# A change to a kernel

A Trainium2 kernel in raw Bass. Each change is traced through the code before it is run; then its result is given, and at the end why.

## The inputs

The reference program's inputs, by name, type and shape:

~~~text
L0_attn_tokens: float32 [1, 2048, 128]
L0_attn_wq: float32 [8, 128, 64]
L0_attn_wk: float32 [8, 128, 64]
L0_attn_wv: float32 [8, 128, 64]
L0_attn_wo: float32 [8, 64, 128]
L0_attn_w_lr: float32 [128, 2]
L0_attn_w_target: float32 [128, 128]
L0_attn_w_gates: float32 [128, 8]
L0_attn_rms_w: float32 [128]
L0_ffn_Wg: float32 [128, 16]
L0_ffn_W1: float32 [16, 128, 256]
L0_ffn_b1: float32 [16, 256]
L0_ffn_W11: float32 [16, 128, 256]
L0_ffn_b11: float32 [16, 256]
L0_ffn_W2: float32 [16, 256, 128]
L0_ffn_b2: float32 [16, 128]
L0_ffn_Ws1: float32 [128, 512]
L0_ffn_bs1: float32 [512]
L0_ffn_Ws11: float32 [128, 512]
L0_ffn_bs11: float32 [512]
L0_ffn_Ws2: float32 [512, 128]
L0_ffn_bs2: float32 [128]
~~~

## The kernel

This version passes the check below. Parts that the changes do not touch are left out, as marked.

~~~python
import concourse.bass as bass
from concourse import mybir
from contextlib import ExitStack
def attention_moe_layer(nc, tokens, wq, wk, wv, wo, w_gates, rms_w, Wg, W1, b1, W11, b11, W2, b2,
                        Ws1, bs1, Ws11, bs11, Ws2, bs2, out):
    f32, f32r, bf16 = mybir.dt.float32, mybir.dt.float32r, mybir.dt.bfloat16
    i32, u32 = mybir.dt.int32, mybir.dt.uint32
    ALU, ACT, X = mybir.AluOpType, mybir.ActivationFunctionType, mybir.AxisListType.X
    P = 128
    N, D = tokens.shape[1], tokens.shape[2]
    HEADS, DH = wq.shape[0], wq.shape[2]
    E, H = W1.shape[0], W1.shape[2]
    HS = Ws1.shape[1]
    NT = N // P
    PAIRS = HEADS // 2
    BANK = 512
    BT = BANK // P
    NC = N // BANK
    TOPK = 2
    UP = 2 * H
    HB = H // P
    SB = HS // P
    SLOT_TILES = TOPK * N // P + E
    SLOTS = SLOT_TILES * P
    ROUND = 4
    ROUNDS = SLOT_TILES // ROUND + 1
    IDS = 8
    RMS_EPS = 2.0 ** -23
    LN_EPS = 1e-5
    SCALE = DH ** -0.5
    MASKED = -1e30
    ORDER = list(range(0, NT, 2)) + list(reversed(range(1, NT, 2)))
    chunks = [[(c, min(BANK, (t + 1) * P - c * BANK)) for c in range(t // BT + 1)] for t in ORDER]
    QK_FILLS = 4 * NC
    V_FILLS = NC
    GROUPS = 2 * sum(len(c) for c in chunks)
    FILLS = QK_FILLS + V_FILLS + GROUPS
    RING = 4
    first = {}
    for s in range(NT):
        for h in range(2):
            first[s, h] = 2 * sum(len(c) for c in chunks[:s]) + h * len(chunks[s])
    def first_fill(s, h):
        return QK_FILLS + V_FILLS + first[s, h]
    def group_end(s, h):
        return first[s, h] + len(chunks[s])
    def step_units(s):
        units = []
        if s < NT:
            units += [("scores", s, h, c, w) for h in range(2) for c, w in chunks[s]]
        stages = [units]
        if 1 <= s <= NT:
            stages.append([("turn", s - 1, h, c, w) for h in range(2) for c, w in chunks[s - 1]])
        if 2 <= s < NT + 2:
            stages.append([("times_v", s - 2, 0, c, w) for c, w in chunks[s - 2]])
        if s >= 3:
            stages.append([("times_wo", s - 3, 0, 0, 0)])
        return spread(stages)
    def spread(stages):
        placed = [((i + 0.5) / len(u), k, x) for k, u in enumerate(stages) for i, x in enumerate(u)]
        return [x for _, _, x in sorted(placed, key=lambda y: y[:2])]
    STEPS = [x for s in range(NT) for x in step_units(s)]
    DRAIN = [step_units(s) for s in range(NT, NT + 3)]
    PROJECT = [("project", n, 0, 0, 0) for n in range(QK_FILLS + V_FILLS)]
    share = -(-QK_FILLS // len(DRAIN))
    DRAIN_PROJECT = [x for k, u in enumerate(DRAIN)
                     for x in spread([u, PROJECT[:QK_FILLS][k * share:(k + 1) * share]])] + PROJECT[QK_FILLS:]
    DRAIN = [x for u in DRAIN for x in u]
    ctx = ExitStack()
    with ctx:
        def sb(name, shape, dt, stack=ctx):
            return stack.enter_context(nc.sbuf_tensor(name, shape, dt))
        def sem(name):
            return ctx.enter_context(nc.semaphore(name))
        x_acc = sb("x_acc", [P, NT, D], f32)
        ws_up = sb("ws_up", [P, 2, HS], f32)
        ws_down = sb("ws_down", [P, SB, D], f32)
        wq_sb = sb("wq_sb", [P, HEADS, DH], f32)
        wk_sb = sb("wk_sb", [P, HEADS, DH], f32)
# ... lines 80 to 97 left out
        ones_b = sb("ones_b", [P, P], bf16)
        tri_b = sb("tri_b", [P, P], bf16)
        attn = ExitStack()
        tT = sb("tT", [P, N], f32, attn)
        q_hl = [sb(f"q_hl{h}", [P, N], f32r, attn) for h in range(2)]
        k_h = [sb(f"k_h{h}", [P, N], f32r, attn) for h in range(2)]
        k_l = [sb(f"k_l{h}", [P, N], f32r, attn) for h in range(2)]
        v_sb = sb("v_sb", [P, NT, P], f32, attn)
        probs = [[sb(f"probs{b}{h}", [P, N], f32, attn) for h in range(2)] for b in range(2)]
        xn = probs[0][0][:, :].rearrange("p (n d) -> p n d", d=D)
        probsT = [[sb(f"probsT{b}{h}", [P, NT, P], f32, attn) for h in range(2)] for b in range(2)]
        wqk_d = sb("wqk_d", [P, 4, 2, DH], f32, attn)
        wo_p = sb("wo_p", [P, D], f32, attn)
        outT = [[sb(f"outT{b}{h}", [P, P], f32, attn) for h in range(2)] for b in range(2)]
        gate1 = sb("gate1", [P, NT, HEADS], f32, attn)
        cmax = sb("cmax", [P, 2, NC], f32, attn)
        nmax = sb("nmax", [P, 2 * NT], f32, attn)
        rsum = sb("rsum", [P, 2 * NT], f32, attn)
        rden = sb("rden", [P, 2, 2], f32, attn)
# ... lines 117 to 128 left out
        routed = sb("routed", [P, NT * E], bf16, moe)
        rank = sb("rank", [P, NT, E], f32, moe)
        before = sb("before", [P, NT + 1, E], f32, moe)
# ... lines 132 to 149 left out
        rows = sb("rows", [P, TOPK, NT, D + 1], f32, moe)
# ... lines 151 to 157 left out
        y_sb = sb("y_sb", [P, 2, D], f32, moe)
        yg = sb("yg", [P, TOPK, NT, D], f32, moe)
        moe.close()
        x_sorted = nc.dram_tensor("x_sorted", (SLOTS, D + 1), f32, kind="Internal").ap()
        y_rows = nc.dram_tensor("y_rows", (TOPK * N + SLOTS, D), f32, kind="Internal").ap()
        def bank(name):
            return ctx.enter_context(nc.psum_tensor(name, [P, BANK], f32))
        ps_s = [bank(f"ps_s{i}") for i in range(RING)]
        ps_t = [bank(f"ps_t{i}") for i in range(2)]
        ps_pv = bank("ps_pv")
        ps_wo = bank("ps_wo")
        x_in, w_in, wo_in, gw_in = sem("x_in"), sem("w_in"), sem("wo_in"), sem("gw_in")
        moe_in, shw_in, bias_in, brow_in = sem("moe_in"), sem("shw_in"), sem("bias_in"), sem("brow_in")
        out_done = sem("out_done")
        zero_set, zfill, consts, ident_set = sem("zero_set"), sem("zfill"), sem("consts"), sem("ident_set")
        pool_step = sem("pool_step")
        dve_step, act_step = sem("dve_step"), sem("act_step")
        bias_split = sem("bias_split")
        ms_ready, std_ready, xn_ready, xnT_ready, tT_ready = (sem(n) for n in (
            "ms_ready", "std_ready", "xn_ready", "xnT_ready", "tT_ready"))
        z_ready, ez_ready, gate_ready = sem("z_ready"), sem("ez_ready"), sem("gate_ready")
        pair_w, pair_wo = sem("pair_w"), sem("pair_wo")
        fill, freed, high = sem("fill"), sem("freed"), sem("high")
        row_max, exp_done = sem("row_max"), sem("exp_done")
        turned, moved0, moved1 = sem("turned"), sem("moved0"), sem("moved1")
        pv_done, out_ready, wo_done, acc_done = sem("pv_done"), sem("out_ready"), sem("wo_done"), sem("acc_done")
        loop_step = sem("loop_step")
        var_ready, ln_std, x1_ready = sem("var_ready"), sem("ln_std"), sem("x1_ready")
        x1T_psum, x1T_ready = sem("x1T_psum"), sem("x1T_ready")
        lg_psum, lg_ready, gexp = sem("lg_psum"), sem("lg_ready"), sem("gexp")
        routed_ready, count_psum, slots_ready, expert_ready = (sem(n) for n in (
            "routed_ready", "count_psum", "slots_ready", "expert_ready"))
# ... lines 190 to 198 left out
        hidT_psum, hidT_ready, down_e, y_ready = (sem(n) for n in (
            "hidT_psum", "hidT_ready", "down_e", "y_ready"))
        fin_var, fin_std, fin_ready = sem("fin_var"), sem("fin_std"), sem("fin_ready")
        def loaded(n, b):
            return (n + (2 - b)) * 8
        def expert_slots(engine, slot):
            slot(0, -1, up=False, turn_hidden=False, down=False)
            slot(0, 0, turn_hidden=False, down=False)
            slot(0, 1, down=False)
            slot(0, 2)
            slot(0, 3)
            with engine.Fori(1, ROUNDS - 2) as r:
                for j in range(ROUND):
                    slot(r, j)
            slot(ROUNDS - 2, 0)
            slot(ROUNDS - 2, 1)
            slot(ROUNDS - 2, 2)
            slot(ROUNDS - 2, 3, turn_next=False)
            slot(ROUNDS - 1, 0, up=False, turn_next=False)
            slot(ROUNDS - 1, 1, up=False, turn_next=False, turn_hidden=False)
        ONE = 1
        block = ctx.enter_context(nc.Block())
        @block.sync
        def _(sp):
            for s in (wo_done, pv_done, turned, freed, moved0, moved1, out_ready, acc_done):
                sp.sem_inc(s, ONE)
            sp.dma_start(x_acc[:, :, :], tokens[0].rearrange("(n p) d -> p n d", p=P)).then_inc(x_in, 16)
            sp.dma_start(rmsw[:, :], rms_w.rearrange("(p a) -> p a", a=1)).then_inc(gw_in, 16)
            sp.dma_start(wgate_sb[:, :], w_gates).then_inc(gw_in, 16)
            sp.dma_start(wr_sb[:, :], Wg).then_inc(gw_in, 16)
            sp.dma_start(wq_sb[:, :, :], wq.rearrange("h d e -> d h e")).then_inc(w_in, 16)
            sp.dma_start(wk_sb[:, :, :], wk.rearrange("h d e -> d h e")).then_inc(w_in, 16)
            sp.dma_start(wv_sb[:, :].rearrange("d (h e) -> d h e", h=HEADS),
                         wv.rearrange("h d e -> d h e")).then_inc(w_in, 16)
# ... lines 233 to 237 left out
                sp.dma_start(bs_col[:, 0, :], bs1.rearrange("(m p) -> p m", p=P)).then_inc(shw_in, 16)
                sp.dma_start(bs_col[:, 1, :], bs11.rearrange("(m p) -> p m", p=P)).then_inc(shw_in, 16)
            sp.dma_start(bs2_all[:, :], bs2.rearrange("(a d) -> a d", a=1).to_broadcast([P, D])).then_inc(shw_in, 16)
            sp.dma_start(ws_up[:, 0, :], Ws1).then_inc(shw_in, 16)
            sp.dma_start(ws_up[:, 1, :], Ws11).then_inc(shw_in, 16)
            sp.dma_start(ws_down[:, :, :], Ws2.rearrange("(m p) d -> p m d", p=P)).then_inc(shw_in, 16)
            sp.wait_ge(zero_set, 2)
            view = x_sorted.rearrange("(g n p) d -> g p n d", p=P, n=BT)
            for g in range(SLOT_TILES // BT):
                sp.dma_start(view[g, :, :, 0:D], zeros[:, :].rearrange("p (n d) -> p n d", d=D)).then_inc(zfill, 16)
            with nc.allow_non_contiguous_dma("one number of each row, 24 KB"):
                sp.dma_start(x_sorted.rearrange("(n p) d -> p n d", p=P)[:, :, D].bitcast(i32),
                             empty_row[:, :]).then_inc(zfill, 16)
            sp.wait_ge(bias_split, 1)
            for k in range(3):
                sp.dma_start(bias_rows[k:k + 1, :].rearrange("a (e n) -> a e n", e=E),
                             bias_s[:, k, :]).then_inc(brow_in, 16)
            sp.wait_ge(acc_done, ONE + PAIRS * NT)
            sp.dma_start(w_up[:, :, 0:H], W1.rearrange("e d h -> d e h")).then_inc(moe_in, 16)
            sp.dma_start(w_up[:, :, H:], W11.rearrange("e d h -> d e h")).then_inc(moe_in, 16)
# ... lines 258 to 261 left out
            with sp.Fori(1, SLOT_TILES // 2) as i:
                for b in range(2):
                    sp.wait_ge(xgT_psum, i * 2 + (b - 1))
                    sp.wait_ge(row_noted, i * 2 + (b - 1))
                    sp.dma_start(xg[:, b, :], x_sorted[bass.ds(i * (2 * P) + b * P, P), :]).then_inc(xg_in[b], 16)
            for b in range(2):
                sp.wait_ge(y_out[b], 16 * (SLOT_TILES // 2))
# ... lines 269 to 279 left out
        def _(pool):
            nc.gpsimd.memset(ident[:, :], 0.0).then_inc(pool_step, 1)
            nc.gpsimd.memset(mask_b[:, :], 0.0).then_inc(pool_step, 1)
            nc.gpsimd.memset(tri_b[:, :], 1.0).then_inc(pool_step, 1)
            nc.gpsimd.memset(ones_b[:, :], 1.0).then_inc(consts, 1)
            nc.gpsimd.memset(ones3[:, :], 1.0).then_inc(consts, 1)
            nc.gpsimd.memset(zeros[:, :], 0.0).then_inc(zero_set, 1)
            for b in range(2):
                for h in range(2):
                    nc.gpsimd.memset(outT[b][h][:, :], 0.0).then_inc(consts, 1)
            nc.gpsimd.memset(ident_b[:, :], 0.0).then_inc(pool_step, 1)
            nc.gpsimd.iota(empty_row[:, :], pattern=[[P, SLOT_TILES]], base=TOPK * N,
                           channel_multiplier=1).then_inc(zero_set, 1)
# ... lines 293 to 298 left out
                                    fill=MASKED, base=0, pattern=[[-1, P]], channel_multiplier=1).then_inc(consts, 1)
            nc.gpsimd.affine_select(out=tri_b[:, :], in_=tri_b[:, :], compare_op=ALU.is_gt, fill=0.0,
                                    base=0, pattern=[[1, P]], channel_multiplier=-1).then_inc(consts, 1)
            pool.wait_ge(w_in, 48)
            pool.wait_ge(wo_in, 16)
            def project_weights(p):
                for n, w in enumerate((wq_sb, wk_sb)):
                    for a in range(2):
                        nc.gpsimd.tensor_copy(wqk_d[:, 2 * n:2 * n + 2, a, :],
                                              w[:, bass.ds(p * 2, 2), :]).then_inc(pair_w, 1)
            def out_weights(p):
                nc.gpsimd.tensor_copy(wo_p[:, :], wo_sb[:, bass.ds(p, 1), :]
                                      .rearrange("d a e -> d (a e)")).then_inc(pair_wo, 1)
            project_weights(0)
            out_weights(0)
            with pool.Fori(1, PAIRS) as p:
                pool.wait_ge(fill, (p - 1) * FILLS + QK_FILLS)
                project_weights(p)
                pool.wait_ge(wo_done, p * NT + ONE)
                out_weights(p)
            pool.wait_ge(acc_done, ONE + PAIRS * NT)
            nc.gpsimd.iota(ie[:, :, :], pattern=[[0, NT], [1, E]], base=0, channel_multiplier=0,
                           allow_small_or_imprecise_dtypes=True).then_inc(pool_step, 1)
            nc.gpsimd.iota(it[:, :, :, :], pattern=[[ROUND, ROUNDS], [1, IDS], [0, E]], base=-2, channel_multiplier=0,
                           allow_small_or_imprecise_dtypes=True).then_inc(pool_step, 1)
            nc.gpsimd.iota(rows[:, :, :, D].bitcast(i32), pattern=[[N, TOPK], [P, NT]], base=0,
                           channel_multiplier=1).then_inc(pool_step, 1)
# ... lines 326 to 334 left out
            def send(n, b):
                pool.wait_ge(row_noted, n + 1)
                nc.gpsimd.tensor_copy(row_now[:, b:b + 1], row_all[:, bass.ds(n, 1)]).then_inc(row_set, 1)
                pool.wait_ge(row_set, n + 1)
                pool.wait_ge(y_ready, n + 1)
                pool.sem_inc(sent, 1)
                nc.gpsimd.indirect_dma_start(
                    out=y_rows, out_offset=bass.IndirectOffsetOnAxis(ap=row_now[:, b:b + 1], axis=0),
                    in_=y_sb[:, b, :], in_offset=None).then_inc(y_out[b], 16)
            for b in range(2):
                send(b, b)
# ... lines 346 to 350 left out
        def _(act):
# ... lines 352 to 354 left out
            nc.scalar.activation(gate1[:, :, :].rearrange("p n h -> p (n h)"), ps_t[0][:, 0:NT * HEADS], ACT.Exp,
                                 scale=-1.0).then_inc(ez_ready, 1)
            def project(p, n):
                if n < QK_FILLS:
                    w, c = n // NC, n % NC
                    act.wait_ge(fill, p * FILLS + (n + 1))
                    dst = q_hl[w] if w < 2 else k_h[w - 2]
                    nc.scalar.activation(dst[:, c * BANK:(c + 1) * BANK], ps_s[n % RING][:, :],
                                         ACT.Copy).then_inc(high, 1)
            for _, n, *_ in PROJECT:
                project(0, n)
            with act.Fori(0, PAIRS) as p:
                def exps(s, h):
                    w = (ORDER[s] + 1) * P
                    row = slice(2 * s + h, 2 * s + h + 1)
                    act.wait_ge(row_max, p * (2 * NT) + (2 * s + h + 1))
                    nc.scalar.activation(probs[s % 2][h][:, 0:w], probs[s % 2][h][:, 0:w], ACT.Exp,
                                         bias=nmax[:, row], scale=SCALE,
                                         accum_out=rsum[:, row]).then_inc(exp_done, 1)
                def move(s, h, c, w):
                    g = first[s, h] + c
                    if g % 2 == 0:
                        if s >= 2:
                            act.wait_ge(pv_done, p * NT + (ONE + s - 1))
                        act.wait_ge(turned, p * GROUPS + (ONE + g + 1))
                        nc.scalar.activation(
                            probsT[s % 2][h][:, c * BT:c * BT + w // P, :].rearrange("p n i -> p (n i)"),
                            ps_t[0][:, 0:w], ACT.Copy).then_inc(moved0, 1)
                def unload(s):
                    act.wait_ge(pv_done, p * NT + (ONE + s + 1))
                    act.wait_ge(wo_done, p * NT + (ONE + max(s - 1, 0)))
                    for h in range(2):
                        rows = slice(h * DH, (h + 1) * DH)
                        nc.scalar.activation(outT[s % 2][h][rows, :], ps_pv[rows, 0:P], ACT.Copy).then_inc(out_ready, 1)
                def run(units):
                    for stage, s, h, c, w in units:
                        if stage == "project":
                            project((p + 1).with_bounds(max_val=PAIRS - 1), s)
                        elif stage == "scores" and (c, w) == chunks[s][-1]:
                            exps(s, h)
                        elif stage == "turn":
                            move(s, h, c, w)
                        elif stage == "times_v" and (c, w) == chunks[s][-1]:
                            unload(s)
# ... lines 399 to 405 left out
            act.wait_ge(x1_ready, NT)
            nc.scalar.activation(rows[:, 1, :, 0:D], rows[:, 0, :, 0:D], ACT.Copy).then_inc(rows_ready, 1)
            act.wait_ge(gexp, 1)
            nc.scalar.activation(gat[:, 1, :], gat[:, 0, :], ACT.Exp).then_inc(gexp, 1)
# ... lines 410 to 418 left out
            def expert_slot(r, j, up=True, turn_next=True, turn_hidden=True, down=True):
                n, b, o = r * ROUND + j, j % 2, 1 - j % 2
                if up:
                    act.wait_ge(up_e, n + 1)
                    nc.scalar.activation(sil[:, b, :], ps_s[b][:, 0:H], ACT.Silu).then_inc(sil_e, 1)
                if turn_next:
                    act.wait_ge(xgT_psum, n + 2)
                    nc.scalar.activation(xgT[:, o, :], ps_t[o][:, 0:P], ACT.Copy).then_inc(xgT_ready, 1)
                if down:
                    if not isinstance(n, int) or n >= 4:
                        act.wait_ge(y_out[b], loaded(n - 4, b))
                    act.wait_ge(down_e, n - 1)
                    nc.scalar.activation(y_sb[:, b, :], (ps_pv, ps_wo)[b][:, 0:D], ACT.Copy).then_inc(y_ready, 1)
            expert_slots(act, expert_slot)
            for c in range(NC):
                cols = slice(c * BT, (c + 1) * BT)
                act.wait_ge(fin_var, c + 1)
                nc.scalar.activation(rstd[:, 0, cols], rstd[:, 1, cols], ACT.Sqrt).then_inc(fin_std, 1)
        @block.vector
        def _(dve):
            steps = [0]
            def link(ins):
                steps[0] += 1
                ins.then_inc(dve_step, 1)
                dve.wait_ge(dve_step, steps[0])
            dve.wait_ge(x_in, 16)
            for t in range(NT):
                ins = nc.vector.tensor_tensor_reduce(out=xn[:, t, :], in0=x_acc[:, t, :], in1=x_acc[:, t, :],
                                                     scale=1.0 / D, scalar=RMS_EPS, op0=ALU.mult, op1=ALU.add,
                                                     accum_out=stat[:, 0, t:t + 1])
            ins.then_inc(ms_ready, 1)
            dve.wait_ge(bias_in, 48)
            link(nc.vector.tensor_copy(bias_s[:, 0, :], bias_e[:, :]))
# ... lines 452 to 465 left out
            dve.wait_ge(ez_ready, 1)
            nc.vector.tensor_scalar(gate1[:, :, :], gate1[:, :, :], 1.0, None, ALU.add).then_inc(gate_ready, 1)
            dve.wait_ge(gate_ready, 1)
            dve.wait_ge(consts, 8)
            def project(p, n):
                w, c = n // NC, n % NC
                cols = slice(c * BANK, (c + 1) * BANK)
                if n >= QK_FILLS:
                    dve.wait_ge(fill, p * FILLS + (n + 1))
                    dve.wait_ge(pv_done, p * NT + ONE)
                    ins = nc.vector.tensor_copy(v_sb[:, c * BT:(c + 1) * BT, :].rearrange("p n e -> p (n e)"),
                                                ps_s[n % RING][:, :])
                else:
                    dve.wait_ge(high, p * QK_FILLS + (n + 1))
                    if w < 2:
                        ins = nc.vector.tensor_tensor(q_hl[w][DH:, cols], ps_s[n % RING][DH:, :],
                                                      q_hl[w][DH:, cols].bitcast(f32), ALU.subtract)
                    else:
                        ins = nc.vector.tensor_tensor(k_l[w - 2][:, cols], ps_s[n % RING][:, :],
                                                      k_h[w - 2][:, cols].bitcast(f32), ALU.subtract)
                ins.then_inc(freed, 1)
            for _, n, *_ in PROJECT:
                project(0, n)
            LINKS = 5 * NT
            with dve.Fori(0, PAIRS) as p:
                count = [0]
                def link_in(ins):
                    count[0] += 1
                    ins.then_inc(loop_step, 1)
                    dve.wait_ge(loop_step, p * LINKS + count[0])
                def scores(s, h, c, w):
                    n = first_fill(s, h) + c
                    if c == 0 and s >= 2:
                        dve.wait_ge(turned, p * GROUPS + (ONE + group_end(s - 2, h)))
                    dve.wait_ge(fill, p * FILLS + (n + 1))
                    nc.vector.tensor_scalar(
                        probs[s % 2][h][:, c * BANK:c * BANK + w], ps_s[n % RING][:, 0:w], 1.0, None,
                        ALU.mult, ALU.max, accum_out=cmax[:, h, c:c + 1]).then_inc(freed, 1)
                    if c == len(chunks[s]) - 1:
                        row = slice(2 * s + h, 2 * s + h + 1)
                        dve.wait_ge(freed, p * FILLS + (ONE + n + 1))
                        link_in(nc.vector.tensor_reduce(nmax[:, row], cmax[:, h, 0:c + 1], X, ALU.max, negate=True))
                        nc.vector.tensor_scalar(nmax[:, row], nmax[:, row], SCALE, None, ALU.mult).then_inc(row_max, 1)
                def move(s, h, c, w):
                    g = first[s, h] + c
                    if g % 2 == 1:
                        if s >= 2:
                            dve.wait_ge(pv_done, p * NT + (ONE + s - 1))
                        dve.wait_ge(turned, p * GROUPS + (ONE + g + 1))
                        nc.vector.tensor_copy(
                            probsT[s % 2][h][:, c * BT:c * BT + w // P, :].rearrange("p n i -> p (n i)"),
                            ps_t[1][:, 0:w]).then_inc(moved1, 1)
                def add(s):
                    t = ORDER[s]
                    dve.wait_ge(exp_done, p * (2 * NT) + (2 * s + 2))
                    r = rden[:, s % 2, :]
                    link_in(nc.vector.tensor_tensor(r, rsum[:, 2 * s:2 * s + 2],
                                                    gate1[:, t, bass.ds(p * 2, 2)], ALU.mult))
                    link_in(nc.vector.reciprocal(r, r))
                    dve.wait_ge(wo_done, p * NT + (ONE + s + 1))
                    link_in(nc.vector.scalar_tensor_tensor(
                        out=x_acc[:, t, :], in0=ps_wo[:, 0:D], scalar=rden[:, s % 2, 0:1], in1=x_acc[:, t, :],
                        op0=ALU.mult, op1=ALU.add))
                    nc.vector.scalar_tensor_tensor(
                        out=x_acc[:, t, :], in0=ps_wo[:, D:2 * D], scalar=rden[:, s % 2, 1:2], in1=x_acc[:, t, :],
                        op0=ALU.mult, op1=ALU.add).then_inc(acc_done, 1)
                def run(units):
                    for stage, s, h, c, w in units:
                        if stage == "project":
                            project((p + 1).with_bounds(max_val=PAIRS - 1), s)
                        elif stage == "scores":
                            scores(s, h, c, w)
                        elif stage == "turn":
                            move(s, h, c, w)
                        elif stage == "times_wo":
                            add(s)
# ... lines 542 to 550 left out
            def statistics(src, tiles):
                for t in tiles:
                    ins = nc.vector.bn_stats(bn[:, t, :], src(t))
                link(ins)
                for t in tiles:
                    ins = nc.vector.bn_aggr(mv[:, t, :], bn[:, t, :])
                link(ins)
# ... lines 558 to 565 left out
            for c in range(NC):
                dve.wait_ge(x1T_psum, c + 1)
                nc.vector.tensor_copy(xT[:, c * BANK:(c + 1) * BANK], ps_s[c][:, :]).then_inc(x1T_ready, 1)
            dve.wait_ge(lg_psum, 1)
            link(nc.vector.tensor_copy(logits[:, :, :].rearrange("p n e -> p (n e)"), ps_t[0][:, 0:NT * E]))
# ... lines 571 to 584 left out
            nc.vector.tensor_tensor(routed[:, :].rearrange("p (n e) -> p n e", e=E), hot[:, 0], hot[:, 1],
                                    ALU.add).then_inc(routed_ready, 1)
            nc.vector.tensor_tensor(gat[:, 0, :], top8[:, :, 1], top8[:, :, 0], ALU.subtract).then_inc(gexp, 1)
            dve.wait_ge(count_psum, 1)
            link(nc.vector.tensor_copy(rank[:, :, :].rearrange("p n e -> p (n e)"), ps_t[1][:, 0:NT * E]))
            link(nc.vector.memset(before[:, 0, :], 0.0))
            for t in range(NT):
                link(nc.vector.tensor_tensor(before[:, t + 1, :], before[:, t, :],
                                             ps_pv[:, t * E:(t + 1) * E], ALU.add))
            link(nc.vector.tensor_scalar(tiles_a[:, :], before[:, NT, :], float(P - 1), None, ALU.add))
            link(nc.vector.tensor_copy(cnt_i[:, :], tiles_a[:, :]))
            link(nc.vector.tensor_scalar(cnt_i[:, :], cnt_i[:, :], P.bit_length() - 1, None,
                                         ALU.logical_shift_right))
            link(nc.vector.tensor_copy(tiles_n[:, :], cnt_i[:, :]))
            link(nc.vector.tensor_copy(tiles_a[:, :], tiles_n[:, :]))
# ... lines 600 to 626 left out
            def shared_add(c):
                dve.wait_ge(down_s, c + 1)
                sh = shared[:, c * BT:(c + 1) * BT, :].rearrange("p n d -> p (n d)")
                nc.vector.tensor_tensor(sh, ps_t[c % 2][:, :], sh, ALU.add).then_inc(shared_done, 1)
# ... lines 631 to 642 left out
            def expert_slot(r, j, up=True, turn_next=True, turn_hidden=True, down=True):
                n, b, o = r * ROUND + j, j % 2, 1 - j % 2
                if turn_hidden:
                    dve.wait_ge(hidT_psum, n)
                    nc.vector.tensor_copy(hidT[:, o, :], ps_s[2 + o][:, 0:H]).then_inc(hidT_ready, 1)
                if turn_next:
                    dve.wait_ge(xg_in[o], loaded(n + 1, o))
                    nc.vector.tensor_copy(row_all[:, bass.ds(n + 1, 1)],
                                          xg[:, o, D:D + 1].bitcast(i32)).then_inc(row_noted, 1)
                if up:
                    dve.wait_ge(sil_e, n + 1)
                    nc.vector.tensor_tensor(hid[:, b, :], ps_s[b][:, H:UP], sil[:, b, :], ALU.mult).then_inc(hid_e, 1)
# ... lines 655 to 673 left out
        def _(pe):
            def turn(dst, src):
                return nc.tensor.transpose(dst, src, ident[:, :])
            pe.wait_ge(ident_set, 1)
            for c in range(NC):
                pe.wait_ge(xn_ready, BT * (c + 1))
                for j in range(BT):
                    mm = turn(ps_s[c][:, j * P:(j + 1) * P], xn[:, c * BT + j, :])
                mm.then_inc(xnT_ready, 1)
            pe.wait_ge(gw_in, 48)
            pe.wait_ge(tT_ready, NC)
            for t in range(NT):
                mm = nc.tensor.matmul(ps_t[0][:, t * HEADS:(t + 1) * HEADS], tT[:, t * P:(t + 1) * P],
                                      wgate_sb[:, :], start=True, stop=True)
            mm.then_inc(z_ready, 1)
            pe.wait_ge(w_in, 48)
            pe.wait_ge(consts, 8)
            pe.wait_ge(ident_set, 2)
            pe.wait_ge(ez_ready, 1)
            def free_bank(p, n):
                pe.wait_ge(freed, p * FILLS + (ONE + max(n - RING + 1, 0)))
            def project(p, n):
                w, c = n // NC, n % NC
                if n == 0:
                    pe.wait_ge(pair_w, p * 4 + 4)
                free_bank(p, n)
                if n < QK_FILLS:
                    mm = nc.tensor.matmul(ps_s[n % RING][:, :], wqk_d[:, w].rearrange("d a e -> d (a e)"),
                                          tT[:, c * BANK:(c + 1) * BANK], start=True, stop=True)
                else:
                    for j in range(BT):
                        t = c * BT + j
                        mm = nc.tensor.matmul(ps_s[n % RING][:, j * P:(j + 1) * P], tT[:, t * P:(t + 1) * P],
                                              wv_sb[:, bass.ds(p * P, P)], start=True, stop=True)
                mm.then_inc(fill, 1)
            for _, n, *_ in PROJECT:
                project(0, n)
            with pe.Fori(0, PAIRS) as p:
                def scores(s, h, c, w):
                    n = first_fill(s, h) + c
                    t = ORDER[s]
                    if s == 0 and h == 0:
                        pe.wait_ge(freed, p * FILLS + (ONE + QK_FILLS))
                    free_bank(p, n)
                    q = q_hl[h][:, t * P:(t + 1) * P]
                    nc.tensor.matmul(ps_s[n % RING][:, 0:w], q, k_h[h][:, c * BANK:c * BANK + w],
                                     start=True, stop=False)
                    if c == len(chunks[s]) - 1:
                        nc.tensor.matmul(ps_s[n % RING][:, w - P:w], ident_b[:, :], mask_b[:, :],
                                         start=False, stop=False, skip_group_check=True)
                    nc.tensor.matmul(ps_s[n % RING][:, 0:w], q, k_l[h][:, c * BANK:c * BANK + w],
                                     start=False, stop=True).then_inc(fill, 1)
                def turn_probs(s, h, c, w):
                    g = first[s, h] + c
                    if c == 0:
                        pe.wait_ge(exp_done, p * (2 * NT) + (2 * s + h + 1))
                    pe.wait_ge((moved0, moved1)[g % 2], p * (GROUPS // 2) + (ONE + g // 2))
                    for j in range(w // P):
                        at = c * BANK + j * P
                        mm = turn(ps_t[g % 2][:, j * P:(j + 1) * P], probs[s % 2][h][:, at:at + P])
                    mm.then_inc(turned, 1)
                def times_v(s, c, w):
                    t = ORDER[s]
                    if c == 0:
                        if s == 0:
                            pe.wait_ge(freed, p * FILLS + (ONE + QK_FILLS + V_FILLS))
                        done = group_end(s, 1)
                        pe.wait_ge(moved0, p * (GROUPS // 2) + (ONE + (done + 1) // 2))
                        pe.wait_ge(moved1, p * (GROUPS // 2) + (ONE + done // 2))
                        pe.wait_ge(out_ready, p * (2 * NT) + (ONE + 2 * s))
                    for j in range(c * BT, c * BT + w // P):
                        for h in range(2):
                            rows = slice(h * DH, (h + 1) * DH)
                            mm = nc.tensor.matmul(ps_pv[rows, 0:P], v_sb[:, j, rows], probsT[s % 2][h][:, j, :],
                                                  start=(j == 0), stop=(j == t))
                    if j == t:
                        mm.then_inc(pv_done, 1)
                def times_wo(s):
                    pe.wait_ge(out_ready, p * (2 * NT) + (ONE + 2 * s + 2))
                    if s == 0:
                        pe.wait_ge(pair_wo, p + 1)
                    pe.wait_ge(acc_done, p * NT + (ONE + s))
                    for h in range(2):
                        mm = nc.tensor.matmul(ps_wo[:, h * D:(h + 1) * D], outT[s % 2][h][:, :], wo_p[:, :],
                                              start=True, stop=True)
                    mm.then_inc(wo_done, 1)
                def run(units):
                    for stage, s, h, c, w in units:
                        if stage == "project":
                            project((p + 1).with_bounds(max_val=PAIRS - 1), s)
                        elif stage == "scores":
                            scores(s, h, c, w)
                        elif stage == "turn":
                            turn_probs(s, h, c, w)
                        elif stage == "times_v":
                            times_v(s, c, w)
                        else:
                            times_wo(s)
# ... lines 772 to 776 left out
            for c in range(NC):
                pe.wait_ge(x1_ready, BT * (c + 1))
                for j in range(BT):
                    mm = turn(ps_s[c][:, j * P:(j + 1) * P], rows[:, 0, c * BT + j, 0:D])
                mm.then_inc(x1T_psum, 1)
            pe.wait_ge(x1T_ready, NC)
            for t in range(NT):
                mm = nc.tensor.matmul(ps_t[0][:, t * E:(t + 1) * E], xT[:, t * P:(t + 1) * P], wr_sb[:, :],
                                      start=True, stop=True)
            mm.then_inc(lg_psum, 1)
            pe.wait_ge(routed_ready, 1)
            nc.tensor.matmul(ps_t[1][:, 0:NT * E], tri_b[:, :], routed[:, :], start=True, stop=True)
            nc.tensor.matmul(ps_pv[:, 0:NT * E], ones_b[:, :], routed[:, :], start=True, stop=True).then_inc(count_psum, 1)
            pe.wait_ge(shw_in, 16 * 6)
            def shared_down(c):
                pe.wait_ge(act_done, SB * (c + 1))
                if c >= 2:
                    pe.wait_ge(shared_done, c - 1)
                for j in range(BT):
                    for m in range(SB):
                        mm = nc.tensor.matmul(ps_t[c % 2][:, j * P:(j + 1) * P],
                                              act_s[:, c % 2, m, j * P:(j + 1) * P], ws_down[:, m, :],
                                              start=(m == 0), stop=(m == SB - 1))
                mm.then_inc(down_s, 1)
            pe.wait_ge(slots_ready, 1)
            for c in range(NC):
                for m in range(SB):
# ... lines 804 to 806 left out
                    for a in range(2):
                        mm = nc.tensor.matmul(ps_s[2 * (n % 2) + a][:, :], ws_up[:, a, m * P:(m + 1) * P],
                                              xT[:, c * BANK:(c + 1) * BANK], start=True, stop=True)
                    mm.then_inc(up_s, 1)
                if c >= 1:
                    shared_down(c - 1)
# ... lines 813 to 819 left out
            def load_experts(r):
                pe.load(regs, exp_i[0:1, bass.ds(r * IDS, IDS)])
            load_experts(0)
            def expert_slot(r, j, up=True, turn_next=True, turn_hidden=True, down=True):
# ... lines 824 to 827 left out
                if up:
# ... lines 829 to 834 left out
                    nc.tensor.matmul(ps_s[b][:, :], xgT[:, b, :],
                                     w_up[:, bass.ds(e, 1), :].rearrange("p a n -> p (a n)"),
                                     start=False, stop=True).then_inc(up_e, 1)
                    if j == 0:
                        load_experts(r + 1)
                if turn_hidden:
# ... lines 841 to 843 left out
                    for m in range(HB):
                        mm = turn(ps_s[2 + o][:, m * P:(m + 1) * P], hid[:, o, m * P:(m + 1) * P])
                    mm.then_inc(hidT_psum, 1)
                if turn_next:
                    pe.wait_ge(xg_in[o], loaded(n + 1, o))
                    if not isinstance(n, int) or n >= 1:
                        pe.wait_ge(xgT_ready, n)
                    turn(ps_t[o][:, 0:P], xg[:, o, 0:D]).then_inc(xgT_psum, 1)
                if down:
                    e = experts[j]
                    pe.wait_ge(hidT_ready, n - 1)
                    if not isinstance(n, int) or n >= 4:
                        pe.wait_ge(y_ready, n - 3)
                    y = (ps_pv, ps_wo)[b][:, 0:D]
                    nc.tensor.matmul(y, ones3[:, :], bias_rows[:, bass.ds(e * (UP + D) + UP, D)],
                                     start=True, stop=False)
                    for m in range(HB):
                        mm = nc.tensor.matmul(y, hidT[:, b, m * P:(m + 1) * P],
                                              w_down[:, bass.ds(e, 1), m, :].rearrange("p a n -> p (a n)"),
                                              start=False, stop=(m == HB - 1))
                    mm.then_inc(down_e, 1)
            expert_slots(pe, expert_slot)
_INS = ['L0_attn_tokens', 'L0_attn_wq', 'L0_attn_wk', 'L0_attn_wv', 'L0_attn_wo', 'L0_attn_w_gates', 'L0_attn_rms_w',
        'L0_ffn_Wg', 'L0_ffn_W1', 'L0_ffn_b1', 'L0_ffn_W11', 'L0_ffn_b11', 'L0_ffn_W2', 'L0_ffn_b2',
        'L0_ffn_Ws1', 'L0_ffn_bs1', 'L0_ffn_Ws11', 'L0_ffn_bs11', 'L0_ffn_Ws2', 'L0_ffn_bs2']
def kernel(**inputs):
# ... lines 870 to 875 left out
    for name in _INS:
# ... lines 877 to 879 left out
        aps[short] = nc.dram_tensor(f"in_{name}", a.shape, _mybir.dt.from_np(a.dtype), kind="ExternalInput").ap()
    aps["out"] = nc.dram_tensor("out_0", (1, 2048, 128), _mybir.dt.float32, kind="ExternalOutput").ap()
# ... lines 882 to 885 left out
~~~

## The check

Each version is built for the chip and then run in the instruction-level simulator with its race detector on. The run must end, and the outputs must be finite and agree with the reference within bounds. A version can fail by a data race, a semaphore race, a deadlock, NaN or inf, wrong values, a read of memory that it has not written, or a refusal by the build. The simulator fills memory that was never written with NaN and refuses most reads of bytes that still belong to an earlier tile.

## Change 1, to the kernel above

~~~diff
--- before.py
+++ after.py
@@ -31,7 +31,7 @@
     MASKED = -1e30
     ORDER = list(range(0, NT, 2)) + list(reversed(range(1, NT, 2)))
     chunks = [[(c, min(BANK, (t + 1) * P - c * BANK)) for c in range(t // BT + 1)] for t in ORDER]
-    QK_FILLS = 4 * NC
+    QK_FILLS = 2 * NC
     V_FILLS = NC
     GROUPS = 2 * sum(len(c) for c in chunks)
     FILLS = QK_FILLS + V_FILLS + GROUPS
@@ -106,7 +106,7 @@
         probs = [[sb(f"probs{b}{h}", [P, N], f32, attn) for h in range(2)] for b in range(2)]
         xn = probs[0][0][:, :].rearrange("p (n d) -> p n d", d=D)
         probsT = [[sb(f"probsT{b}{h}", [P, NT, P], f32, attn) for h in range(2)] for b in range(2)]
-        wqk_d = sb("wqk_d", [P, 4, 2, DH], f32, attn)
+        wkq_p = sb("wkq_p", [P, 2, P], f32, attn)
         wo_p = sb("wo_p", [P, D], f32, attn)
         outT = [[sb(f"outT{b}{h}", [P, P], f32, attn) for h in range(2)] for b in range(2)]
         gate1 = sb("gate1", [P, NT, HEADS], f32, attn)
@@ -176,7 +176,7 @@
         ms_ready, std_ready, xn_ready, xnT_ready, tT_ready = (sem(n) for n in (
             "ms_ready", "std_ready", "xn_ready", "xnT_ready", "tT_ready"))
         z_ready, ez_ready, gate_ready = sem("z_ready"), sem("ez_ready"), sem("gate_ready")
-        pair_w, pair_wo = sem("pair_w"), sem("pair_wo")
+        pair_w, pair_wo, k_twice = sem("pair_w"), sem("pair_wo"), sem("k_twice")
         fill, freed, high = sem("fill"), sem("freed"), sem("high")
         row_max, exp_done = sem("row_max"), sem("exp_done")
         turned, moved0, moved1 = sem("turned"), sem("moved0"), sem("moved1")
@@ -241,6 +241,17 @@
             sp.dma_start(ws_up[:, 0, :], Ws1).then_inc(shw_in, 16)
             sp.dma_start(ws_up[:, 1, :], Ws11).then_inc(shw_in, 16)
             sp.dma_start(ws_down[:, :, :], Ws2.rearrange("(m p) d -> p m d", p=P)).then_inc(shw_in, 16)
+            with sp.Fori(0, PAIRS) as p:
+                for c in range(NC):
+                    cols = slice(c * BANK, (c + 1) * BANK)
+                    sp.wait_ge(high, p * QK_FILLS + (c + 1))
+                    for h in range(2):
+                        rows, other = slice(h * DH, (h + 1) * DH), slice((1 - h) * DH, (2 - h) * DH)
+                        sp.dma_start(k_h[h][other, cols].bitcast(f32), k_h[h][rows, cols].bitcast(f32)).then_inc(k_twice, 16)
+                    sp.wait_ge(freed, p * FILLS + (ONE + c + 1))
+                    for h in range(2):
+                        rows, other = slice(h * DH, (h + 1) * DH), slice((1 - h) * DH, (2 - h) * DH)
+                        sp.dma_start(k_l[h][other, cols].bitcast(f32), k_l[h][rows, cols].bitcast(f32)).then_inc(k_twice, 16)
             sp.wait_ge(zero_set, 2)
             view = x_sorted.rearrange("(g n p) d -> g p n d", p=P, n=BT)
             for g in range(SLOT_TILES // BT):
@@ -302,10 +313,9 @@
             pool.wait_ge(w_in, 48)
             pool.wait_ge(wo_in, 16)
             def project_weights(p):
-                for n, w in enumerate((wq_sb, wk_sb)):
-                    for a in range(2):
-                        nc.gpsimd.tensor_copy(wqk_d[:, 2 * n:2 * n + 2, a, :],
-                                              w[:, bass.ds(p * 2, 2), :]).then_inc(pair_w, 1)
+                for n, w in enumerate((wk_sb, wq_sb)):
+                    nc.gpsimd.tensor_copy(wkq_p[:, n, :].rearrange("d (a e) -> d a e", a=2),
+                                          w[:, bass.ds(p * 2, 2), :]).then_inc(pair_w, 1)
             def out_weights(p):
                 nc.gpsimd.tensor_copy(wo_p[:, :], wo_sb[:, bass.ds(p, 1), :]
                                       .rearrange("d a e -> d (a e)")).then_inc(pair_wo, 1)
@@ -358,9 +368,11 @@
                 if n < QK_FILLS:
                     w, c = n // NC, n % NC
                     act.wait_ge(fill, p * FILLS + (n + 1))
-                    dst = q_hl[w] if w < 2 else k_h[w - 2]
-                    nc.scalar.activation(dst[:, c * BANK:(c + 1) * BANK], ps_s[n % RING][:, :],
-                                         ACT.Copy).then_inc(high, 1)
+                    for h in range(2):
+                        rows = slice(h * DH, (h + 1) * DH)
+                        ins = nc.scalar.activation((k_h, q_hl)[w][h][rows, c * BANK:(c + 1) * BANK],
+                                                   ps_s[n % RING][rows, :], ACT.Copy)
+                    ins.then_inc(high, 1)
             for _, n, *_ in PROJECT:
                 project(0, n)
             with act.Fori(0, PAIRS) as p:
@@ -385,7 +397,7 @@
                     act.wait_ge(wo_done, p * NT + (ONE + max(s - 1, 0)))
                     for h in range(2):
                         rows = slice(h * DH, (h + 1) * DH)
-                        nc.scalar.activation(outT[s % 2][h][rows, :], ps_pv[rows, 0:P], ACT.Copy).then_inc(out_ready, 1)
+                        nc.scalar.activation(outT[s % 2][h][rows, :], ps_pv[rows, (s % 2) * P:(s % 2 + 1) * P], ACT.Copy).then_inc(out_ready, 1)
                 def run(units):
                     for stage, s, h, c, w in units:
                         if stage == "project":
@@ -477,12 +489,12 @@
                                                 ps_s[n % RING][:, :])
                 else:
                     dve.wait_ge(high, p * QK_FILLS + (n + 1))
-                    if w < 2:
-                        ins = nc.vector.tensor_tensor(q_hl[w][DH:, cols], ps_s[n % RING][DH:, :],
-                                                      q_hl[w][DH:, cols].bitcast(f32), ALU.subtract)
-                    else:
-                        ins = nc.vector.tensor_tensor(k_l[w - 2][:, cols], ps_s[n % RING][:, :],
-                                                      k_h[w - 2][:, cols].bitcast(f32), ALU.subtract)
+                    for h in range(2):
+                        rows = slice(h * DH, (h + 1) * DH)
+                        free = slice((1 - h) * DH, (2 - h) * DH)
+                        low = (k_l[h][rows, cols], q_hl[h][free, cols])[w]
+                        ins = nc.vector.tensor_tensor(low, ps_s[n % RING][rows, :],
+                                                      (k_h, q_hl)[w][h][rows, cols].bitcast(f32), ALU.subtract)
                 ins.then_inc(freed, 1)
             for _, n, *_ in PROJECT:
                 project(0, n)
@@ -695,10 +707,10 @@
             def project(p, n):
                 w, c = n // NC, n % NC
                 if n == 0:
-                    pe.wait_ge(pair_w, p * 4 + 4)
+                    pe.wait_ge(pair_w, p * 2 + 2)
                 free_bank(p, n)
                 if n < QK_FILLS:
-                    mm = nc.tensor.matmul(ps_s[n % RING][:, :], wqk_d[:, w].rearrange("d a e -> d (a e)"),
+                    mm = nc.tensor.matmul(ps_s[n % RING][:, :], wkq_p[:, w, :],
                                           tT[:, c * BANK:(c + 1) * BANK], start=True, stop=True)
                 else:
                     for j in range(BT):
@@ -714,6 +726,7 @@
                     t = ORDER[s]
                     if s == 0 and h == 0:
                         pe.wait_ge(freed, p * FILLS + (ONE + QK_FILLS))
+                        pe.wait_ge(k_twice, p * (64 * NC) + 64 * NC)
                     free_bank(p, n)
                     q = q_hl[h][:, t * P:(t + 1) * P]
                     nc.tensor.matmul(ps_s[n % RING][:, 0:w], q, k_h[h][:, c * BANK:c * BANK + w],
@@ -740,11 +753,11 @@
                         done = group_end(s, 1)
                         pe.wait_ge(moved0, p * (GROUPS // 2) + (ONE + (done + 1) // 2))
                         pe.wait_ge(moved1, p * (GROUPS // 2) + (ONE + done // 2))
-                        pe.wait_ge(out_ready, p * (2 * NT) + (ONE + 2 * s))
+                        pe.wait_ge(out_ready, p * (2 * NT) + (ONE + max(2 * s - 2, 0)))
                     for j in range(c * BT, c * BT + w // P):
                         for h in range(2):
                             rows = slice(h * DH, (h + 1) * DH)
-                            mm = nc.tensor.matmul(ps_pv[rows, 0:P], v_sb[:, j, rows], probsT[s % 2][h][:, j, :],
+                            mm = nc.tensor.matmul(ps_pv[rows, (s % 2) * P:(s % 2 + 1) * P], v_sb[:, j, rows], probsT[s % 2][h][:, j, :],
                                                   start=(j == 0), stop=(j == t))
                     if j == t:
                         mm.then_inc(pv_done, 1)
~~~

### Trace

1. Hunks in order.
 - Constants: `QK_FILLS` drops from `4 * NC` to `2 * NC`, which moves `FILLS`, `first_fill`, `share` and `PROJECT`.
 - SBUF: `wqk_d` becomes `wkq_p` [128, 2, 128] f32, the same 1 KiB per partition.
 - Semaphore `k_twice` is new.
 - SP: a `Fori` of SBUF-to-SBUF DMAs copies halves of `k_h` and `k_l`, placed before the zero fill.
 - Pool: two weight copies per pair, `pair_w` +2.
 - ACT `project`: two half copies into `k_h` or `q_hl`. ACT `unload`: reads `ps_pv` columns `(s % 2) * P`.
 - DVE `project`: two half subtractions into `k_l` or `q_hl`.
 - PE: `pair_w` wait, `k_twice` wait, a weaker `out_ready` wait, and `times_v` writing alternate columns of `ps_pv`.

2. Counts. N=2048 gives NT=16, NC=4. Chunk lengths over `ORDER` are 1,1,2,2,3,3,4,4,4,4,3,3,2,2,1,1, a sum of 40, so `GROUPS`=80. `FILLS` = 8+4+80 = 92, and 92 % 4 = 0. In-pair index n still picks the same bank of `ps_s` in every pair. `share` = ceil(8/3) = 3, so the slices 0:3, 3:6, 6:8 cover all eight projections.

3. Weights. `wkq_p[:, n, :]` viewed as [128, 2, 64] matches `w[:, bass.ds(p * 2, 2), :]`. Two increments per pair meet `p * 2 + 2`. Pool rewrites it only after `fill` reaches `(p - 1) * FILLS + QK_FILLS`, when all eight projections of pair p-1 are done. That closes.

4. Layout of K and Q. n=0..3 is K (w=0), n=4..7 is Q (w=1). Head 0 puts the high part of q in rows 0:64 and the low part in 64:128; head 1 is mirrored. Once K occupies both halves, the 128-row contraction gives qh·kh + ql·kh, then qh·kl + ql·kl. The order of halves does not alter the sum. For the low part of q, the inputs start at partition 0 (or 64) and the output at 64 (or 0). The two inputs share a start; the Vector rules in the Trainium skill track the output's start quadrant apart from the inputs'. One input is in PSUM and one in SBUF, which is legal.

5. Do the SP copies read finished bytes? For chunk c, `sp.wait_ge(high, p * QK_FILLS + (c + 1))` matches ACT's increment for n=c. It sits on the second of two activations, and the queue is strict FIFO. For `k_l`, `freed` reaches p·92 + 1 + c + 1 exactly at DVE's n=c. Both sides are bitcast to f32, so no DMA cast arises. Source and destination halves are disjoint.

6. Are the copies finished before use and before rewriting? Each pair issues 4·4 DMAs of 16, which is 256 = `64 * NC`. PE waits for p·256 + 256 at the first score. Since this is the whole total, no partial mixture of completions can meet it. ACT's K rewrite for p+1 needs a `fill` that PE issues after the scores of p, hence after that wait. No overlap remains.

7. Can SP stall the kernel? Its loop depends on `high` and `freed` from projections, none of which waits on a later SP DMA in the printed lines. `zfill` and `brow_in` are issued later; the waits on them are in left-out lines and are not guessed at.

8. Now `ps_pv`. The old wait for tile s was `ONE + 2 * s`, meaning both halves of `unload(s-1)` were done. The new one is `ONE + max(2 * s - 2, 0)`: only `unload(s-2)`. Column reuse is sound, since s and s-2 share columns. Data of s-1 stay too: `start=True` clears bits, not data, and tile s-1's groups are already complete.

9. Can PE's `times_v(s)` meet ACT's `unload(s-1)` in one bank? `ps_pv` is a single [128, 512] f32 bank. Columns 0:128 and 128:256 lie in the same 2 KiB bank, and both accesses cover rows 0:64 and 64:128. The Trainium skill's PSUM page states that a TensorE write and a ScalarE read of one bank and quadrant collide even at disjoint columns, so ordering is required by bank and quadrant.

10. Is there another order? Take p=0, s=1. Step 2 on ACT, by `spread`: `move` of g=2 at 0.25, `exps(2,0)` at 0.375, `unload(0)` at 0.5, `exps(2,1)` at 0.875. Step 3 on PE: scores of 3 and turns of 2 at 0.125 and 0.375, then `times_v(1)` at 0.5, then `times_wo(0)` at 0.5 but a later stage.
 - `out_ready` ≥ 1 is met by SP's initial increment.
 - `moved0` ≥ ONE + (4+1)//2 = 3 is met by ACT's g=0 and g=2, before `unload(0)`. `moved1` comes from DVE.
 - The turns at 0.125 and 0.375 are for h=0 and need `exp_done` ≥ 5, from `exps(2,0)`, also before `unload(0)`. The turn of g=4 needs `moved0` ≥ 3, the same value.
 - `freed` comes from DVE, whose scores and moves wait on `turned`, `fill` and `pv_done`, none tied to `unload(0)`.
 - `times_wo(0)` does wait for `out_ready` ≥ 3, but follows `times_v(1)`.
 Nothing orders the two accesses.

11. A middle trip, s=8 (length 4; tile 7 also 4). In step 9 ACT's last move is at 1 - 0.75/4 = 0.8125, while `unload(7)` is at 0.875, so `moved0` does not cover it. In step 10 the first `times_v(8)` is at 0.125, before the h=1 turn whose `exp_done` wait would cover it. It is open again. For the last, s=15, ACT's move is at 0.25 and `unload(14)` at 0.5; the first `times_v(15)` at 0.5 precedes `times_wo(14)`. The hazard recurs through the loop.

12. Remaining places: `unload` still waits on `pv_done` for its own tile, and `outT` reuse keeps its `wo_done` wait. Both hold.

13. Weighing: the K copies and counts hold on the printed lines. The unordered PE write and ACT read of bank `ps_pv`, first possible at tile 1 of pair 0, is the fault met first. The expected result is a race report for a PSUM bank conflict. The residual doubt is whether timing or the detector's granularity lets disjoint columns through, and whether the build objects to the f32r buffers being filled by DMA.

Verdict before the run: it fails with a data race (chance of passing: 14 in 100).

### Result

The version failed with a data race.

~~~text
PsumBankConflict: PSUM bank conflict (core 0): PE WRITE(ps_pv) and the earlier Activation READ(ps_pv) both use PSUM bank 6, partitions 0-31, and nothing orders them: the earlier instruction is Activation instruction #26 and engine PE is only synchronized with Activation instructions through #25.
Prior Instruction I-505 : ACT Activation wait:S[wo_done]>=R[Activation_tmp_502] out=[dt.float32@outT00_set:[[128, 64], [1, 128]]] in=[dt.float32@ps_pv_set:[[512, 64], [1, 128]], 0, 1, 0] func=ActivationFunctionType.Copy  update:S[out_ready]++1
Current Instruction I-3151 :  PE Matmult wait:S[out_ready]>=R[PE_tmp_3061] out=[dt.float32@ps_pv_set+128:[[512, 64], [1, 128]]] in=[dt.float32@probsT10_set:[[2048, 128], [1, 128]], dt.float32@v_sb_set:[[2048, 128], [1, 64]]] start_tensor_calc=True stop_tensor_calc=False tile_size=(128, 64) tile_position=(0, 0) 
~~~

## Trying a fix

Steps 9 and 10 found this: I-505 is the ACT `unload(0)` read and I-3151 the PE `times_v(1)` write at `ps_pv` +128, in bank 6. The weakened `out_ready` line is the fault. All eight banks are taken, so tile s must wait for both halves of `unload(s-1)`.

~~~diff
--- before.py
+++ after.py
@@ -754,5 +754,5 @@
                         pe.wait_ge(moved0, p * (GROUPS // 2) + (ONE + (done + 1) // 2))
                         pe.wait_ge(moved1, p * (GROUPS // 2) + (ONE + done // 2))
-                        pe.wait_ge(out_ready, p * (2 * NT) + (ONE + max(2 * s - 2, 0)))
+                        pe.wait_ge(out_ready, p * (2 * NT) + (ONE + 2 * s))
                     for j in range(c * BT, c * BT + w // P):
                         for h in range(2):
~~~

For s=1 the wait becomes 3, so both reads of `unload(0)` end before the write; later tiles follow alike. `unload(s-1)` is in step s+1 and `times_v(s)` in step s+2, so no cycle arises. The alternating columns and the K copies stay. The remaining risk is a fault hidden behind this one, in the later pairs' `k_twice` copies or in the left-out users of the delayed zero fill. It seems small. Chance of passing: 87 in 100.

The patched version passed the check.

The run confirms that the restored wait orders the `ps_pv` bank; the patched version was not run on a chip. The patch cures the fault and gives up the overlap of `times_v(s)` with `unload(s-1)`, so the alternating columns no longer buy anything. "All eight banks are taken, so tile s must wait" is false in its "so": `ps_wo` uses 256 of 512 columns, so two alternating banks could each hold both outputs, with other waits.

## Why change 1 failed

The Trainium skill's PSUM page gives the deciding rule: accesses by two engines to one PSUM bank and 32-partition quadrant must be ordered, even at disjoint columns. Before the change, `ONE + 2 * s` on `out_ready` gave that order.

A chip is at risk too: the page measures `PSUM_COLLISION` and corrupted reads when such accesses overlap in time. Not run here.

The trace in hindsight. The forecast was right. Step 9 supplied the rule, and step 10 decided the case by showing that neither `moved0` ≥ 3 nor `exp_done` ≥ 5 covers `unload(0)`.

Step 1 is wrong in one size: `wqk_d` [128, 4, 2, 64] f32 took 2 KiB per partition, so `wkq_p` at 1 KiB is half of it, not the same. This has no bearing on the race. Recounted and confirmed: chunk sum 40, `GROUPS` 80, `FILLS` 92, 256 `k_twice` increments per pair, and the s=8 positions 0.8125 and 0.875.

The s=15 trip in step 11 rests on left-out lines: the call that runs the drain units is not printed. Its positions are also those of `step_units` alone. `DRAIN_PROJECT` spreads those units again among the projections, which puts `move` at 1/8, `unload(14)` at 3/8 and `times_v(15)` at 0.25. Step 7 also leaves unseen waits open.

The result settles the doubt in step 13 about disjoint columns: the checker goes by bank and quadrant, not by column. The pass of the patched version, which keeps the K copies, settles that the build and simulator accept the DMA-filled f32r buffers.

To carry over. When a change double-buffers a PSUM tile by columns and relaxes its wait, check whether both halves share a 2 KiB bank and quadrant. If they do, the writer must still be ordered against the other half's reader on another engine, by the old wait or by another.
